# A change to a kernel

A Trainium2 kernel in raw Bass. Each change is traced through the code before it is run; then its result is given, and at the end why.

## The inputs

The reference program's inputs, by name, type and shape:

~~~text
x: float32 [2048, 256]
adj: float32 [2048, 2048]
L0_gnn_W_neigh: float32 [256, 256]
L0_gnn_b_neigh: float32 [256]
L0_gnn_W_self: float32 [256, 256]
L0_gnn_b_self: float32 [256]
L0_ffn_Wg: float32 [256, 8]
L0_ffn_bg: float32 [8]
L0_ffn_W1: float32 [8, 256, 1024]
L0_ffn_b1: float32 [8, 1024]
L0_ffn_W2: float32 [8, 1024, 256]
L0_ffn_b2: float32 [8, 256]
~~~

## The kernel

This version passes the check below. Parts that the changes do not touch are left out, as marked.

~~~python
from contextlib import ExitStack
import concourse.bass as bass
from concourse import mybir
F32 = mybir.dt.float32
F32R = mybir.dt.float32r
BF16 = mybir.dt.bfloat16
I32 = mybir.dt.int32
U32 = mybir.dt.uint32
ALU = mybir.AluOpType
ACT = mybir.ActivationFunctionType
AX = mybir.AxisListType
Rows = bass.IndirectOffsetOnAxis
P = 128
EPS = 1e-5
TOPK = 2
SLOT = 2 * P
NOWHERE = 1 << 20
def gnn_moe_kernel(nc, x, adj_t, wn_t, ws_t, b_neigh, b_self, wg, bg, w12, b1_t, b2, out):
    N, D = x.shape
    E, F = b1_t.shape[0], b1_t.shape[1] * b1_t.shape[2]
    T = N // P
    DC = D // P
    FC = F // P
    G1 = D + 2
    HALF = N // 2
    WW = DC * F + FC * D
    WCH = WW // 4
    SLOTS = (TOPK * N + E * SLOT - 1) // SLOT
    NS = SLOTS + 1
    PAIR_ROWS = E * N + SLOT
    assert T % 2 == 0 and SLOTS % 2 == 1 and DC == 2 and FC % 2 == 0 and WCH == F
    z_rows = nc.dram_tensor("z_rows", (N, D), F32, kind="Internal").ap()
    pairs = nc.dram_tensor("pairs", (PAIR_ROWS, 4), F32, kind="Internal").ap()
    with ExitStack() as ctx:
        def sb(name, shape, dt=F32):
            return ctx.enter_context(nc.sbuf_tensor(name, shape, dt))
        def sem(name):
            return ctx.enter_context(nc.semaphore(name))
        def sems(name, n=2):
            return [sem(f"{name}{j}") for j in range(n)]
        ident = sb("ident", [P, P])
        upper = sb("upper", [P, P], BF16)
        ones = sb("ones", [P, P], BF16)
# ... lines 44 to 49 left out
        bias = sb("bias", [P, D])
        x_sb = sb("x_sb", [P, T, D])
        self_sb = sb("self_sb", [P, T, D])
        stats = sb("stats", [P, T, 6])
        mv = sb("mv", [P, T, 2])
# ... lines 55 to 63 left out
        sm = sb("sm", [P, 16])
        lg = sb("lg", [P, E])
        top = sb("top", [P, 2, 8])
        top_i = sb("top_i", [P, 8], U32)
        hot = sb("hot", [P, TOPK, E])
        hot_pos = sb("hot_pos", [P, TOPK, E])
        mask = sb("mask", [P, E], BF16)
        base0 = sb("base0", [P, E])
        base = sb("base", [P, E])
        pos = sb("pos", [P, E])
        warm = sb("warm", [P, 2])
        slot_i = sb("slot_i", [P, 2, TOPK], I32)
        pair = sb("pair", [P, 2, TOPK, 4])
        fill = sb("fill", [P, PAIR_ROWS // P, 4])
        thr = sb("thr", [1, 8])
        tri = sb("tri", [1, E, E])
        iota_s = sb("iota_s", [1, NS])
        tb8 = sb("tb8", [1, 2, E, E])
        cnt = sb("cnt", [1, 3, E])
# ... lines 83 to 101 left out
        def adj_split(b, part):
            at = T * (G1 + D) + (2 * b + part) * N
            return split[:, at:at + N]
        def w_split(b, part):
            return split[:, (2 * b + part) * WW:(2 * b + part + 1) * WW]
# ... lines 107 to 109 left out
        bank = [ctx.enter_context(nc.psum_tensor(f"bank{j}", [P, 512], F32)) for j in range(8)]
# ... lines 111 to 116 left out
        dve_own = sem("dve_own")
# ... lines 118 to 124 left out
        acc_done, acc_read = sem("acc_done"), sem("acc_read")
        var_ready, std_ready, z_ready = sem("var_ready"), sem("std_ready"), sem("z_ready")
        x1_out, z_out = sems("x1_out"), sems("z_out")
        zt_r_ps, zt_r_sb, logit_ps = sem("zt_r_ps"), sem("zt_r_sb"), sem("logit_ps")
        mask_ready, rank_ps, slot_ready = sem("mask_ready"), sem("rank_ps"), sem("slot_ready")
        route = sem("route")
        place_own = sem("place_own")
        pair_ready = sem("pair_ready")
        pair_out = sems("pair_out")
        table_own = sem("table_own")
        table_ready = sem("table_ready")
        w_in, b_in, pair_in = sems("w_in"), sems("b_in"), sems("pair_in")
        w_hi_ready, w_lo_ready = sem("w_hi_ready"), sem("w_lo_ready")
        z_got = [sems(f"z_got{b}_") for b in range(2)]
        zt_ps, zt_hi_ready, zt_lo_ready = sem("zt_ps"), sem("zt_hi_ready"), sem("zt_lo_ready")
        hid_ps, hid_relu, hid_hi, hid_lo = sem("hid_ps"), sem("hid_relu"), sem("hid_hi"), sem("hid_lo")
        ex_ready, coef_step = sem("ex_ready"), sem("coef_step")
        y_ps, y_biased, y_ready = sem("y_ps"), sem("y_biased"), sem("y_ready")
        y_added = sems("y_added")
        idx_kept = sem("idx_kept")
        passed = {e: sem(f"passed_{e}") for e in ("sp", "pool", "dve")}
        NQ = FC // 2
        RELUS = [2 + 6 * (q // 2) + 4 * (q % 2) for q in range(NQ)]
        CHOICE = 4
        LN2 = 9
        def settle(eng, name):
            eng.sem_inc(passed[name], 1)
        with nc.Block() as block:
            @block.sync
            def _(sp):
                x_v = x.rearrange("(t p) d -> p t d", p=P)
# ... lines 156 to 158 left out
                sp.dma_start(gw_raw[:, :, D:2 * D], ws_t.rearrange("(c p) f -> p c f", p=P)).then_inc(gw_in, 16)
                sp.dma_start(bias_n[:], b_neigh[None, :].to_broadcast([P, D])).then_inc(bias_in, 16)
                sp.dma_start(bias_s[:], b_self[None, :].to_broadcast([P, D])).then_inc(bias_in, 16)
                sp.dma_start(wg_sb[:], wg.rearrange("(c p) e -> p c e", p=P)).then_inc(bias_in, 16)
                sp.dma_start(bg_sb[:], bg[None, :].to_broadcast([P, E])).then_inc(bias_in, 16)
                for b in range(2):
                    sp.dma_start(adj_raw[:, b, :], adj_t[b]).then_inc(adj_in[b], 16)
# ... lines 166 to 168 left out
                sp.dma_start(b1_sb[:, 0, :], b1_t[0]).then_inc(b_in[0], 16)
                sp.dma_start(b2_sb[:, 0, :], b2[0:1, :].to_broadcast([P, D])).then_inc(b_in[0], 16)
                for b in range(2):
                    sp.wait_ge(adj_lo, 2 * b + 2)
                    sp.dma_start(adj_raw[:, b, :], adj_t[2 + b]).then_inc(adj_in[b], 16)
                def store(i, b):
                    sp.wait_ge(z_ready, i + 1)
                    sp.dma_start(out[bass.ds(i * P, P), :], x1[:, b, :]).then_inc(x1_out[b], 16)
                    sp.dma_start(z_rows[bass.ds(i * P, P), :], z[:, b, :]).then_inc(z_out[b], 16)
# ... lines 178 to 184 left out
                def load_pairs(b, at):
                    rows = pairs[bass.ds(at, SLOT), :].rearrange("(j p) w -> p j w", p=P)
                    sp.dma_start(slot_pair[:, b, :, :], rows).then_inc(pair_in[b], 16)
                def first_row(s):
                    return sp.value_load(tab[0:1, 1, bass.ds(s, 1)], min_val=0, max_val=E * N)
                def expert(s):
                    return sp.value_load(tab[0:1, 0, bass.ds(s, 1)], min_val=0, max_val=E - 1)
                def load_weights(b, e):
                    sp.dma_start(w_raw[:, b, :], w12[bass.ds(e, 1)].rearrange("a p n -> (a p) n")).then_inc(w_in[b], 16)
                def hold(s, value):
                    sp.wait_ge(s, value)
                    settle(sp, "sp")
                def ahead(s, b, two=True):
                    if two:
                        hold(w_lo_ready, 4 * s + 4)
# ... lines 200 to 203 left out
                        load_pairs(b, first_row(s + 2))
                    if not isinstance(s, int) or s >= 1:
                        hold(y_biased, s)
                    e = expert(s + 1)
                    sp.dma_start(b1_sb[:, 1 - b, :], b1_t[bass.ds(e, 1)].rearrange("a p n -> (a p) n")).then_inc(b_in[1 - b], 16)
                    sp.dma_start(b2_sb[:, 1 - b, :], b2[bass.ds(e, 1), :].to_broadcast([P, D])).then_inc(b_in[1 - b], 16)
                for c in range(TOPK):
                    sp.wait_ge(pair_out[c], 16 * T)
                load_pairs(0, 0)
                sp.wait_ge(table_ready, 1)
                load_pairs(1, first_row(1))
                load_weights(1, expert(1))
                for s in range(2):
                    ahead(s, s)
# ... lines 218 to 226 left out
            def _(pool):
                pool.memset(ones[:], 1.0).then_inc(ones_ready, 1)
                pool.memset(ident[:], 0.0).then_inc(fill_ready, 1)
                pool.memset(upper[:], 1.0)
# ... lines 231 to 234 left out
                pool.memset(g_hi[:, :, D:D + 1].bitcast(F32), 1.0)
                pool.memset(g_hi[:, :, D + 1:D + 2].bitcast(F32), 0.0)
                pool.iota(thr[:], [[SLOT, 8]], base=0, channel_multiplier=0, allow_small_or_imprecise_dtypes=True)
                pool.iota(iota_s[:], [[1, NS]], base=0, channel_multiplier=0, allow_small_or_imprecise_dtypes=True)
                pool.iota(iota_e[:], [[1, E]], base=0, channel_multiplier=0, allow_small_or_imprecise_dtypes=True)
                pool.iota(base0[:], [[N, E]], base=0, channel_multiplier=0, allow_small_or_imprecise_dtypes=True)
                pool.iota(base[:], [[N, E]], base=0, channel_multiplier=0, allow_small_or_imprecise_dtypes=True)
                pool.iota(tokens[:], [[P, T]], base=0, channel_multiplier=1).then_inc(consts, 1)
                pool.wait_ge(consts, 1)
                pool.memset(fill[:, :, 0:1].bitcast(I32), NOWHERE).then_inc(fill_ready, 1)
                pool.affine_select(ident[:], ident[:], [[-1, P]], ALU.not_equal, 1.0, base=0, channel_multiplier=1)
                pool.affine_select(upper[:], upper[:], [[1, P]], ALU.is_gt, 0.0, base=0, channel_multiplier=-1)
                pool.affine_select(tri[:], tri[:], [[1, E], [-1, E]], ALU.is_ge, 0.0, base=0, channel_multiplier=0)
                pool.memset(thr[:, 0:1], -1.0).then_inc(consts, 1)
                pool.wait_ge(fill_out, 16)
                def scatter(i, b):
                    pool.wait_ge(mask_ready, i + 1)
                    t0 = top[:, b, 0:1]
                    pool.tensor_copy(pair[:, b, :, 0:1].bitcast(I32), tokens[:, None, bass.ds(i, 1)].to_broadcast([P, TOPK, 1]))
                    pool.tensor_tensor(pair[:, b, :, 1], top[:, b, 1:2].to_broadcast([P, TOPK]), t0.to_broadcast([P, TOPK]), ALU.subtract)
                    pool.tensor_tensor(pair[:, b, :, 2], top[:, b, 0:TOPK], t0.to_broadcast([P, TOPK]), ALU.subtract).then_inc(pair_ready, 1)
                    pool.wait_ge(pair_ready, i + 1)
                    pool.wait_ge(slot_ready, i + 1)
                    settle(pool, "pool")
                    for c in range(TOPK):
                        pool.indirect_dma_start(pairs, Rows(slot_i[:, b, c:c + 1], 0), pair[:, b, c, :],
                                                None).then_inc(pair_out[c], 16)
                    for c in range(TOPK):
                        pool.wait_ge(pair_out[c], 16 * i + 16)
                    settle(pool, "pool")
                with pool.Fori(0, T // 2) as k:
                    for b in range(2):
                        scatter(2 * k + b, b)
                for b in range(2):
                    pool.wait_ge(z_out[b], 16 * T // 2)
                    pool.wait_ge(x1_out[b], 16 * T // 2)
                def gather(s, b, k):
                    pool.wait_ge(pair_in[b], 16 * k + 16)
                    if not isinstance(s, int) or s >= 2:
                        pool.wait_ge(zt_ps, s - 1)
                    settle(pool, "pool")
                    for j in range(2):
                        pool.indirect_dma_start(zg[:, b, j, :], None, z_rows, Rows(slot_pair[:, b, j, 0:1].bitcast(I32), 0),
                                                bounds_check=N - 1, oob_is_err=False).then_inc(z_got[b][j], 16)
                def add(s, b):
                    pool.wait_ge(y_ready, 2 * s + 2)
                    settle(pool, "pool")
                    for j in range(2):
                        pool.indirect_dma_start(out, Rows(kept[:, b, j:j + 1], 0), y_c[:, b, j, :], None,
                                                bounds_check=N - 1, oob_is_err=False,
                                                compute_op=ALU.add).then_inc(y_added[j], 16)
                    for j in range(2):
                        pool.wait_ge(y_added[j], 16 * s + 16)
                    settle(pool, "pool")
                def keep(b):
                    pool.tensor_copy(kept[:, b, :, None], slot_pair[:, b, :, 0:1].bitcast(I32)).then_inc(idx_kept, 1)
                for b in range(2):
                    gather(b, b, 0)
                    keep(b)
                def turn(s, b, k, more=True):
                    if more:
                        gather(s + 2, b, k + 1)
                    pool.wait_ge(idx_kept, s + 1)
                    add(s, b)
                    if more:
                        keep(b)
# ... lines 301 to 307 left out
            def _(act):
# ... lines 309 to 312 left out
                act.wait_ge(var_all, 1)
                act.activation(ln[:, 1, :], ln[:, 0, :], ACT.Sqrt).then_inc(std_all, 1)
                def rows_high(i, b):
                    act.wait_ge(ht_ps, i + 1)
                    act.activation(zt[:, 2 * D * b:2 * D * b + D], bank[b][:, 0:D], ACT.Copy).then_inc(ht_hi, 1)
                def features_high(i, b):
                    act.wait_ge(gs_ps, i + 1)
                    act.activation(g_hi[:, bass.ds(i, 1), 0:D], bank[2 + b][:, None, 0:D], ACT.Copy).then_inc(g_hi_ready, 1)
                rows_high(0, 0)
                with act.Fori(0, T // 2 - 1) as k:
# ... lines 323 to 328 left out
                def high(i, b, half, k):
                    act.wait_ge(adj_in[b], 16 * k + 16)
                    cols = slice(half * HALF, half * HALF + HALF)
                    act.activation(adj_split(b, 0)[:, cols], adj_raw[:, b, cols], ACT.Copy).then_inc(adj_hi, 1)
                def root(i):
                    act.wait_ge(var_ready, i + 1)
                    act.activation(sm[:, 4:5], sm[:, 3:4], ACT.Sqrt).then_inc(std_ready, 1)
                def logits_in(i):
                    act.wait_ge(zt_r_ps, i + 1)
                    act.activation(ztf[:], bank[6][:, 0:D], ACT.Copy).then_inc(zt_r_sb, 1)
                for b in range(2):
                    for half in range(2):
                        high(b, b, half, 0)
# ... lines 342 to 361 left out
                def high_w(b, c, k):
                    act.wait_ge(w_in[b], 16 * k + 16)
                    cols = slice(c * WCH, c * WCH + WCH)
                    act.activation(w_split(b, 0)[:, cols], w_raw[:, b, cols], ACT.Copy).then_inc(w_hi_ready, 1)
                def high_z(s):
                    act.wait_ge(zt_ps, s + 1)
                    act.activation(zt[:, 0:2 * D], bank[6][:], ACT.Copy).then_inc(zt_hi_ready, 1)
                def slot(s, b, k, more=True):
                    act.wait_ge(pair_in[b], 16 * k + 16)
                    if not isinstance(s, int) or s >= 1:
# ... lines 372 to 376 left out
                    for q in range(NQ):
# ... lines 378 to 380 left out
                        for c in range(2):
                            act.activation(h_raw[:, q % 2, c * SLOT:c * SLOT + SLOT], bank[2 + q][:, c * SLOT:c * SLOT + SLOT],
                                           ACT.Relu, bias=b1_sb[:, b, 2 * q + c:2 * q + c + 1]).then_inc(hid_relu, 1)
                            if q % 2:
                                act.activation(h_hi[:, 2 * q + c, :], bank[2 + q][:, c * SLOT:c * SLOT + SLOT],
                                               ACT.Relu, bias=b1_sb[:, b, 2 * q + c:2 * q + c + 1]).then_inc(hid_relu, 1)
                        if q == 0 and (not isinstance(s, int) or s >= 1):
                            results(s - 1, 1 - b)
# ... lines 389 to 394 left out
                def results(s, b):
                    act.wait_ge(y_biased, s + 1)
                    act.wait_ge(coef_step, 3 * s + 3)
                    if not isinstance(s, int) or s >= 2:
                        act.wait_ge(y_added[0], 16 * s - 16)
                        act.wait_ge(y_added[1], 16 * s - 16)
                    for j in range(2):
                        act.activation(y_c[:, b, j, :], y_b[:, j * D:j * D + D], ACT.Copy,
                                       scale=coef[:, b, j:j + 1]).then_inc(y_ready, 1)
# ... lines 404 to 415 left out
            def _(dve):
                own = [0]
                def link(ins):
                    own[0] += 1
                    ins.then_inc(dve_own, 1)
                    dve.wait_ge(dve_own, own[0])
                for j in range(4):
                    dve.wait_ge(x_in[j], 16)
# ... lines 424 to 428 left out
                link(last)
                dve.tensor_scalar(ln[:, 0, :], mv[:, :, 1], EPS, None, ALU.add).then_inc(var_all, 1)
                dve.wait_ge(std_all, 1)
                link(dve.reciprocal(ln[:, 1, :], ln[:, 1, :]))
# ... lines 433 to 436 left out
                def normed(i, b):
                    dve.tensor_scalar(hn[:, b, None, :], x_sb[:, bass.ds(i, 1), :], mv[:, bass.ds(i, 1), 0], ln[:, 3, bass.ds(i, 1)],
                                      ALU.subtract, ALU.mult).then_inc(hn_ready, 1)
                normed(0, 0)
                normed(1, 1)
                dve.wait_ge(gw_split, 1)
                dve.tensor_tensor(gw_lo[:], gw_raw[:], gw_hi[:], ALU.subtract).then_inc(gw_split, 1)
                dve.wait_ge(bias_in, 64)
                link(dve.tensor_tensor(bias[:], bias_n[:], bias_s[:], ALU.add))
                def rows_low(i, b, more=True):
                    dve.wait_ge(ht_hi, i + 1)
                    dve.tensor_tensor(zt[:, 2 * D * b + D:2 * D * b + 2 * D], bank[b][:, 0:D], zt[:, 2 * D * b:2 * D * b + D],
                                      ALU.subtract).then_inc(ht_lo, 1)
                    if more:
                        normed(i + 2, b)
                def features(i, b):
                    dve.wait_ge(g_hi_ready, i + 1)
                    dve.tensor_tensor(g_lo[:, bass.ds(i, 1), :], bank[2 + b][:, None, 0:D], g_hi[:, bass.ds(i, 1), 0:D],
                                      ALU.subtract)
                    dve.tensor_tensor(self_sb[:, bass.ds(i, 1), :], bank[2 + b][:, None, D:2 * D], bias[:, None, :],
                                      ALU.add).then_inc(g_done, 1)
                rows_low(0, 0)
                with dve.Fori(0, T // 2 - 2) as k:
# ... lines 460 to 466 left out
                def low(i, b, half, k):
                    dve.wait_ge(adj_hi, 2 * i + half + 1)
                    cols = slice(half * HALF, half * HALF + HALF)
                    dve.tensor_tensor(adj_split(b, 1)[:, cols], adj_raw[:, b, cols], adj_split(b, 0)[:, cols],
                                      ALU.subtract).then_inc(adj_lo, 1)
                first = own[0]
                for b in range(2):
# ... lines 474 to 477 left out
                def pick(i, b, step):
                    if step > 0:
                        dve.wait_ge(route, CHOICE * i + step)
                    if step == 0:
                        dve.wait_ge(logit_ps, i + 1)
                        dve.tensor_tensor(lg[:], bank[7][:, 0:E], bg_sb[:], ALU.add).then_inc(route, 1)
                    if step == 1:
                        if not isinstance(i, int) or i >= 2:
                            dve.wait_ge(pair_ready, i - 1)
                        settle(dve, "dve")
                        dve.max(top[:, b, :], lg[:]).then_inc(route, 1)
                    if step == 2:
                        settle(dve, "dve")
                        dve.max_index(top_i[:], top[:, b, :], lg[:]).then_inc(route, 1)
                    if step == 3:
                        dve.tensor_tensor(hot[:], iota_e[:, None, :].to_broadcast([P, TOPK, E]),
                                          top_i[:, 0:TOPK, None].to_broadcast([P, TOPK, E]), ALU.is_equal).then_inc(route, 1)
                    if step == 4:
                        dve.tensor_tensor(mask[:], hot[:, 0, :], hot[:, 1, :], ALU.add).then_inc(mask_ready, 1)
                def place(i, b, step):
                    if step == 0:
                        dve.wait_ge(rank_ps, i + 1)
                        dve.tensor_tensor(pos[:], bank[5][:, 0:E], base[:], ALU.add).then_inc(place_own, 1)
                    if step == 1:
                        dve.wait_ge(place_own, 2 * i + 1)
                        dve.tensor_tensor(hot_pos[:], hot[:], pos[:, None, :].to_broadcast([P, TOPK, E]), ALU.mult).then_inc(place_own, 1)
                        dve.tensor_tensor(base[:], bank[5][:, E:2 * E], base[:], ALU.add)
                    if step == 2:
                        if not isinstance(i, int) or i >= 2:
                            for c in range(TOPK):
                                dve.wait_ge(pair_out[c], 16 * i - 16)
                        dve.wait_ge(place_own, 2 * i + 2)
                        with nc.allow_low_precision(reason="row numbers, exact in float32 and as integers"):
                            dve.tensor_reduce(slot_i[:, b, :], hot_pos[:], AX.X, ALU.add).then_inc(slot_ready, 1)
                def turn(i, b, k, choose=True, placed=True, lows=True):
                    def after(n, plain=False):
                        dve.wait_ge(dve_own, LN2 * i + first + n)
                        if plain:
                            settle(dve, "dve")
                    dve.wait_ge(acc_done, i + 1)
                    dve.tensor_scalar(sm[:, 0:1], bank[b][:, D:D + 1], EPS, None, ALU.add).then_inc(dve_own, 1)
                    if placed:
                        place(i - 3, 1 - b, 0)
                    after(1)
                    dve.reciprocal(sm[:, 1:2], sm[:, 0:1]).then_inc(dve_own, 1)
                    if placed:
                        place(i - 3, 1 - b, 1)
                    if choose:
                        pick(i - 2, b, 0)
                    after(2)
                    dve.scalar_tensor_tensor(out=xt[:, None, :], in0=bank[b][:, None, 0:D], scalar=sm[:, 1:2],
                                             in1=self_sb[:, bass.ds(i, 1), :], op0=ALU.mult, op1=ALU.add).then_inc(acc_read, 1)
                    if placed:
                        place(i - 3, 1 - b, 2)
                    if choose:
                        pick(i - 2, b, 1)
                    dve.wait_ge(acc_read, i + 1)
                    dve.wait_ge(x1_out[b], 16 * k)
                    dve.wait_ge(z_out[b], 16 * k)
                    dve.scalar_tensor_tensor(out=x1[:, b, None, :], in0=xt[:, None, :], scalar=0.0, in1=x_sb[:, bass.ds(i, 1), :],
                                             op0=ALU.max, op1=ALU.add).then_inc(dve_own, 1)
                    if choose:
                        pick(i - 2, b, 2)
                    if lows:
                        low(i + 2, b, 0, k + 1)
                    after(3)
                    dve.bn_stats(stats[:, 0, :], x1[:, b, :]).then_inc(dve_own, 1)
                    if choose:
                        pick(i - 2, b, 3)
                    after(4, plain=True)
                    dve.bn_aggr(mv[:, 0, :], stats[:, 0, :]).then_inc(dve_own, 1)
                    if choose:
                        pick(i - 2, b, 4)
                    after(5)
                    dve.tensor_scalar(sm[:, 3:4], mv[:, 0, 1:2], EPS, None, ALU.add).then_inc(var_ready, 1)
                    if lows:
                        low(i + 2, b, 1, k + 1)
                    dve.wait_ge(std_ready, i + 1)
                    dve.reciprocal(sm[:, 5:6], sm[:, 4:5]).then_inc(dve_own, 1)
                    after(6)
                    dve.scalar_tensor_tensor(out=sm[:, 6:7], in0=sm[:, 5:6], scalar=sm[:, 3:4], in1=sm[:, 5:6],
                                             op0=ALU.mult, op1=ALU.mult).then_inc(dve_own, 1)
                    after(7)
                    dve.tensor_scalar(sm[:, 7:8], sm[:, 6:7], -0.5, 1.5, ALU.mult, ALU.add).then_inc(dve_own, 1)
                    after(8)
                    dve.tensor_tensor(sm[:, 8:9], sm[:, 5:6], sm[:, 7:8], ALU.mult).then_inc(dve_own, 1)
                    after(9)
                    dve.tensor_scalar(z[:, b, :], x1[:, b, :], mv[:, 0, 0:1], sm[:, 8:9], ALU.subtract,
                                      ALU.mult).then_inc(z_ready, 1)
                for i in range(4):
                    turn(i, i % 2, i // 2, choose=i >= 2, placed=i >= 3)
                with dve.Fori(2, T // 2 - 1) as k:
                    for b in range(2):
                        turn(2 * k + b, b, k)
                for i in (T - 2, T - 1):
                    turn(i, i % 2, T // 2 - 1, lows=False)
                for i in (T - 3, T - 2, T - 1):
                    if i > T - 3:
                        for step in range(5):
                            pick(i, i % 2, step)
                    for step in range(3):
                        place(i, i % 2, step)
                tn = [0]
                def tlink(ins):
                    tn[0] += 1
                    ins.then_inc(table_own, 1)
                    dve.wait_ge(table_own, tn[0])
                r0 = slice(0, 1)
                dve.wait_ge(slot_ready, T)
                tlink(dve.tensor_tensor(cnt[:, 0, :], base[r0, :], base0[r0, :], ALU.subtract))
                tlink(dve.tensor_tensor(tb8[:, 0], cnt[:, 0, :, None].to_broadcast([1, E, E]), thr[:, None, :].to_broadcast([1, E, 8]), ALU.is_gt))
                tlink(dve.tensor_reduce(cnt[:, 1, :], tb8[:, 0], AX.X, ALU.add))
                tlink(dve.tensor_tensor(tb8[:, 1], tri[:], cnt[:, 1, None, :].to_broadcast([1, E, E]), ALU.mult))
                tlink(dve.tensor_reduce(cnt[:, 2, :], tb8[:, 1], AX.X, ALU.add))
                tlink(dve.tensor_tensor(ge[:, 0], iota_s[:, :, None].to_broadcast([1, NS, E]), cnt[:, 2, None, :].to_broadcast([1, NS, E]), ALU.is_ge))
                dve.tensor_reduce(tab_f[:, 0, :], ge[:, 0], AX.X, ALU.add)
# ... lines 594 to 599 left out
                dve.tensor_scalar(tab[:, 0, :], tab_f[:, 0, :], float(E - 1), None, ALU.min)
                dve.tensor_scalar(tab[:, 1, :], tab_f[:, 3, :], float(E * N), None, ALU.min).then_inc(table_ready, 1)
                def low_w(b, c, s):
                    dve.wait_ge(w_hi_ready, 4 * s + c + 1)
                    cols = slice(c * WCH, c * WCH + WCH)
                    dve.tensor_tensor(w_split(b, 1)[:, cols], w_raw[:, b, cols], w_split(b, 0)[:, cols],
                                      ALU.subtract).then_inc(w_lo_ready, 1)
                def low_z(s):
                    dve.wait_ge(zt_hi_ready, s + 1)
                    dve.tensor_tensor(zt[:, 2 * D:4 * D], bank[6][:], zt[:, 0:2 * D], ALU.subtract).then_inc(zt_lo_ready, 1)
                def slot(s, b, k, more=True):
                    dve.wait_ge(ex_ready, s + 1)
                    if not isinstance(s, int) or s >= 2:
                        dve.wait_ge(y_ready, 2 * s - 2)
                    dve.tensor_scalar(den[:], ex[:, :, 0], 1.0, None, ALU.add).then_inc(coef_step, 1)
                    dve.wait_ge(coef_step, 3 * s + 1)
                    dve.reciprocal(den[:], den[:]).then_inc(coef_step, 1)
                    dve.wait_ge(coef_step, 3 * s + 2)
                    dve.tensor_tensor(coef[:, b, :], den[:], ex[:, :, 1], ALU.mult).then_inc(coef_step, 1)
                    for q in range(NQ):
                        dve.wait_ge(hid_relu, RELUS[-1] * s + RELUS[q])
# ... lines 621 to 625 left out
                        dve.tensor_tensor(h_lo[:, 2 * q:2 * q + 2, :].rearrange("p a t -> p (a t)"), raw, hi,
                                          ALU.subtract).then_inc(hid_lo, 1)
                    if more:
                        low_w(1 - b, 0, s + 1)
# ... lines 630 to 636 left out
                    dve.tensor_tensor(y_b[:].rearrange("p (j d) -> p j d", j=2), bank[b][:].rearrange("p (j d) -> p j d", j=2),
                                      b2_sb[:, b, None, :].to_broadcast([P, 2, D]), ALU.add).then_inc(y_biased, 1)
                for c in range(4):
                    low_w(0, c, 0)
# ... lines 641 to 648 left out
            def _(pe):
                pe.wait_ge(consts, 2)
                def rows_t(i, b):
                    pe.wait_ge(hn_ready, i + 1)
                    if not isinstance(i, int) or i >= 2:
                        pe.wait_ge(ht_lo, i - 1)
                    for c in range(DC):
                        last = pe.transpose(bank[b][:, c * P:c * P + P], hn[:, b, c * P:c * P + P], ident[:])
                    last.then_inc(ht_ps, 1)
                def products(out_ap, terms):
                    for n, (o, w, m) in enumerate(terms):
                        last = pe.matmul(o, w, m, start=(n == 0), stop=(n == len(terms) - 1), skip_group_check=True)
                    return last
                def features(i, b):
                    pe.wait_ge(ht_lo, i + 1)
                    if not isinstance(i, int) or i >= 2:
                        pe.wait_ge(g_done, i - 1)
                    hi, lo = zt[:, 2 * D * b:2 * D * b + D], zt[:, 2 * D * b + D:2 * D * b + 2 * D]
                    terms = []
                    for c in range(DC):
                        cc = slice(c * P, c * P + P)
                        terms += [(bank[2 + b][:], hi[:, cc], gw_hi[:, c, :]), (bank[2 + b][:], hi[:, cc], gw_lo[:, c, :]),
                                  (bank[2 + b][:], lo[:, cc], gw_hi[:, c, :])]
                    products(None, terms).then_inc(gs_ps, 1)
                pe.wait_ge(gw_split, 2)
                rows_t(0, 0)
# ... lines 675 to 682 left out
                for i in (T - 2, T - 1):
                    features(i, i % 2)
                def aggregate(b, j0, j1):
                    hi, lo = adj_split(b, 0), adj_split(b, 1)
                    for j in range(j0, j1):
                        jj = slice(j * P, j * P + P)
                        pe.matmul(bank[b][:, 0:G1], hi[:, jj], g_hi[:, j, :], start=(j == 0), stop=False, skip_group_check=True)
                        pe.matmul(bank[b][:, 0:D], hi[:, jj], g_lo[:, j, :], start=False, stop=False, skip_group_check=True)
                        last = pe.matmul(bank[b][:, 0:G1], lo[:, jj], g_hi[:, j, :], start=False, stop=(j == T - 1),
                                         skip_group_check=True)
                    return last
                def transpose_z(i, b):
                    pe.wait_ge(z_ready, i + 1)
                    if not isinstance(i, int) or i >= 1:
                        pe.wait_ge(zt_r_sb, i)
                    for c in range(DC):
                        last = pe.transpose(bank[6][:, c * P:c * P + P], z[:, b, c * P:c * P + P], ident[:])
                    last.then_inc(zt_r_ps, 1)
                def logits(i):
                    pe.wait_ge(zt_r_sb, i + 1)
                    if not isinstance(i, int) or i >= 1:
                        pe.wait_ge(mask_ready, i)
                    for c in range(DC):
                        last = pe.matmul(bank[7][:, 0:E], ztf[:, c * P:c * P + P], wg_sb[:, c, :], start=(c == 0), stop=(c == DC - 1))
                    last.then_inc(logit_ps, 1)
                def ranks(i):
                    pe.wait_ge(mask_ready, i + 1)
                    if not isinstance(i, int) or i >= 1:
                        pe.wait_ge(slot_ready, i)
                    pe.matmul(bank[5][:, 0:E], upper[:], mask[:], start=True, stop=True)
                    pe.matmul(bank[5][:, E:2 * E], ones[:], mask[:], start=True, stop=True).then_inc(rank_ps, 1)
                def tile(i, b, back=3):
                    pe.wait_ge(adj_lo, 2 * i + 1)
                    if back >= 2:
                        pe.wait_ge(acc_read, i - 1)
                    aggregate(b, 0, T // 4)
                    if back >= 2:
                        transpose_z(i - 2, b)
                    aggregate(b, T // 4, T // 2)
                    pe.wait_ge(adj_lo, 2 * i + 2)
                    if back >= 2:
                        logits(i - 2)
                    aggregate(b, T // 2, 3 * T // 4)
                    if back >= 3:
                        ranks(i - 3)
                    aggregate(b, 3 * T // 4, T).then_inc(acc_done, 1)
                pe.wait_ge(g_done, T)
                for i in range(4):
                    tile(i, i % 2, back=i)
                with pe.Fori(2, T // 2) as k:
                    for b in range(2):
                        tile(2 * k + b, b)
                transpose_z(T - 2, 0)
                logits(T - 2)
                ranks(T - 3)
                transpose_z(T - 1, 1)
                ranks(T - 2)
                logits(T - 1)
                ranks(T - 1)
                def transpose_slot(s, b, k):
                    for j in range(2):
                        pe.wait_ge(z_got[b][j], 16 * k + 16)
                    if not isinstance(s, int) or s >= 1:
                        pe.wait_ge(zt_lo_ready, s)
                    for j in range(2):
                        for c in range(DC):
                            last = pe.transpose(bank[6][:, c * SLOT + j * P:c * SLOT + j * P + P], zg[:, b, j, c * P:c * P + P], ident[:])
                    last.then_inc(zt_ps, 1)
                def slot(s, b, k, more=True):
                    w_hi, w_lo = w_split(b, 0), w_split(b, 1)
                    z_hi, z_lo = zt[:, 0:2 * D], zt[:, 2 * D:4 * D]
# ... lines 754 to 790 left out
def kernel(x, adj, L0_gnn_W_neigh, L0_gnn_b_neigh, L0_gnn_W_self, L0_gnn_b_self, L0_ffn_Wg, L0_ffn_bg,
# ... lines 792 to 814 left out
    for name, a in arrays.items():
        arrays[name] = a = np.ascontiguousarray(a)
        args[name] = nc.dram_tensor(name, a.shape, mybir.dt.from_np(a.dtype), kind="ExternalInput").ap()
    out = nc.dram_tensor("out", x.shape, F32, kind="ExternalOutput").ap()
# ... lines 819 to 821 left out
~~~

## The check

Each version is built for the chip and then run in the instruction-level simulator with its race detector on. The run must end, and the outputs must be finite and agree with the reference within bounds. A version can fail by a data race, a semaphore race, a deadlock, NaN or inf, wrong values, a read of memory that it has not written, or a refusal by the build. The simulator fills memory that was never written with NaN and refuses most reads of bytes that still belong to an earlier tile.

## Change 1, to the kernel above

~~~diff
--- before.py
+++ after.py
@@ -67,10 +67,11 @@
         top_i = sb("top_i", [P, 8], U32)
         hot = sb("hot", [P, TOPK, E])
         hot_pos = sb("hot_pos", [P, TOPK, E])
-        mask = sb("mask", [P, E], BF16)
+        mask = sb("mask", [P, 2, E], BF16)
+        others = sb("others", [P, P], BF16)
+        first_rows = sb("first_rows", [P, E], BF16)
         base0 = sb("base0", [P, E])
-        base = sb("base", [P, E])
-        pos = sb("pos", [P, E])
+        eps = sb("eps", [P, 1])
         warm = sb("warm", [P, 2])
         slot_i = sb("slot_i", [P, 2, TOPK], I32)
         pair = sb("pair", [P, 2, TOPK, 4])
@@ -128,9 +129,9 @@
         zt_r_ps, zt_r_sb, logit_ps = sem("zt_r_ps"), sem("zt_r_sb"), sem("logit_ps")
         mask_ready, rank_ps, slot_ready = sem("mask_ready"), sem("rank_ps"), sem("slot_ready")
         route = sem("route")
-        place_own = sem("place_own")
+        hot_used = sem("hot_used")
         pair_ready = sem("pair_ready")
-        pair_out = sems("pair_out")
+        pair_out = [sems(f"pair_out{b}_") for b in range(2)]
         table_own = sem("table_own")
         table_ready = sem("table_ready")
         w_in, b_in, pair_in = sems("w_in"), sems("b_in"), sems("pair_in")
@@ -146,7 +147,7 @@
         NQ = FC // 2
         RELUS = [2 + 6 * (q // 2) + 4 * (q % 2) for q in range(NQ)]
         CHOICE = 4
-        LN2 = 9
+        LN2 = 8
         def settle(eng, name):
             eng.sem_inc(passed[name], 1)
         with nc.Block() as block:
@@ -207,8 +208,9 @@
                     e = expert(s + 1)
                     sp.dma_start(b1_sb[:, 1 - b, :], b1_t[bass.ds(e, 1)].rearrange("a p n -> (a p) n")).then_inc(b_in[1 - b], 16)
                     sp.dma_start(b2_sb[:, 1 - b, :], b2[bass.ds(e, 1), :].to_broadcast([P, D])).then_inc(b_in[1 - b], 16)
-                for c in range(TOPK):
-                    sp.wait_ge(pair_out[c], 16 * T)
+                for b in range(2):
+                    for c in range(TOPK):
+                        sp.wait_ge(pair_out[b][c], 16 * T // 2)
                 load_pairs(0, 0)
                 sp.wait_ge(table_ready, 1)
                 load_pairs(1, first_row(1))
@@ -238,16 +240,19 @@
                 pool.iota(iota_s[:], [[1, NS]], base=0, channel_multiplier=0, allow_small_or_imprecise_dtypes=True)
                 pool.iota(iota_e[:], [[1, E]], base=0, channel_multiplier=0, allow_small_or_imprecise_dtypes=True)
                 pool.iota(base0[:], [[N, E]], base=0, channel_multiplier=0, allow_small_or_imprecise_dtypes=True)
-                pool.iota(base[:], [[N, E]], base=0, channel_multiplier=0, allow_small_or_imprecise_dtypes=True)
+                pool.iota(first_rows[:], [[N // P, E]], base=0, channel_multiplier=0, allow_small_or_imprecise_dtypes=True)
+                pool.memset(others[:], 1.0)
+                pool.memset(eps[:], EPS)
                 pool.iota(tokens[:], [[P, T]], base=0, channel_multiplier=1).then_inc(consts, 1)
                 pool.wait_ge(consts, 1)
                 pool.memset(fill[:, :, 0:1].bitcast(I32), NOWHERE).then_inc(fill_ready, 1)
                 pool.affine_select(ident[:], ident[:], [[-1, P]], ALU.not_equal, 1.0, base=0, channel_multiplier=1)
                 pool.affine_select(upper[:], upper[:], [[1, P]], ALU.is_gt, 0.0, base=0, channel_multiplier=-1)
+                pool.affine_select(others[:], others[:], [[-1, P]], ALU.is_ge, 0.0, base=0, channel_multiplier=1)
                 pool.affine_select(tri[:], tri[:], [[1, E], [-1, E]], ALU.is_ge, 0.0, base=0, channel_multiplier=0)
                 pool.memset(thr[:, 0:1], -1.0).then_inc(consts, 1)
                 pool.wait_ge(fill_out, 16)
-                def scatter(i, b):
+                def scatter(i, b, k):
                     pool.wait_ge(mask_ready, i + 1)
                     t0 = top[:, b, 0:1]
                     pool.tensor_copy(pair[:, b, :, 0:1].bitcast(I32), tokens[:, None, bass.ds(i, 1)].to_broadcast([P, TOPK, 1]))
@@ -255,16 +260,15 @@
                     pool.tensor_tensor(pair[:, b, :, 2], top[:, b, 0:TOPK], t0.to_broadcast([P, TOPK]), ALU.subtract).then_inc(pair_ready, 1)
                     pool.wait_ge(pair_ready, i + 1)
                     pool.wait_ge(slot_ready, i + 1)
+                    for c in range(TOPK):
+                        pool.wait_ge(pair_out[b][c], 16 * k)
                     settle(pool, "pool")
                     for c in range(TOPK):
                         pool.indirect_dma_start(pairs, Rows(slot_i[:, b, c:c + 1], 0), pair[:, b, c, :],
-                                                None).then_inc(pair_out[c], 16)
-                    for c in range(TOPK):
-                        pool.wait_ge(pair_out[c], 16 * i + 16)
-                    settle(pool, "pool")
+                                                None).then_inc(pair_out[b][c], 16)
                 with pool.Fori(0, T // 2) as k:
                     for b in range(2):
-                        scatter(2 * k + b, b)
+                        scatter(2 * k + b, b, k)
                 for b in range(2):
                     pool.wait_ge(z_out[b], 16 * T // 2)
                     pool.wait_ge(x1_out[b], 16 * T // 2)
@@ -332,7 +336,7 @@
                     act.activation(adj_split(b, 0)[:, cols], adj_raw[:, b, cols], ACT.Copy).then_inc(adj_hi, 1)
                 def root(i):
                     act.wait_ge(var_ready, i + 1)
-                    act.activation(sm[:, 4:5], sm[:, 3:4], ACT.Sqrt).then_inc(std_ready, 1)
+                    act.activation(sm[:, 4:5], mv[:, 0, 1:2], ACT.Sqrt, bias=eps[:]).then_inc(std_ready, 1)
                 def logits_in(i):
                     act.wait_ge(zt_r_ps, i + 1)
                     act.activation(ztf[:], bank[6][:, 0:D], ACT.Copy).then_inc(zt_r_sb, 1)
@@ -493,20 +497,17 @@
                         dve.tensor_tensor(hot[:], iota_e[:, None, :].to_broadcast([P, TOPK, E]),
                                           top_i[:, 0:TOPK, None].to_broadcast([P, TOPK, E]), ALU.is_equal).then_inc(route, 1)
                     if step == 4:
-                        dve.tensor_tensor(mask[:], hot[:, 0, :], hot[:, 1, :], ALU.add).then_inc(mask_ready, 1)
-                def place(i, b, step):
+                        dve.tensor_tensor(mask[:, b, :], hot[:, 0, :], hot[:, 1, :], ALU.add).then_inc(mask_ready, 1)
+                def place(i, b, k, step):
                     if step == 0:
                         dve.wait_ge(rank_ps, i + 1)
-                        dve.tensor_tensor(pos[:], bank[5][:, 0:E], base[:], ALU.add).then_inc(place_own, 1)
+                        dve.tensor_tensor(hot_pos[:], hot[:], bank[5][:, None, 0:E].to_broadcast([P, TOPK, E]),
+                                          ALU.mult).then_inc(hot_used, 1)
                     if step == 1:
-                        dve.wait_ge(place_own, 2 * i + 1)
-                        dve.tensor_tensor(hot_pos[:], hot[:], pos[:, None, :].to_broadcast([P, TOPK, E]), ALU.mult).then_inc(place_own, 1)
-                        dve.tensor_tensor(base[:], bank[5][:, E:2 * E], base[:], ALU.add)
-                    if step == 2:
                         if not isinstance(i, int) or i >= 2:
                             for c in range(TOPK):
-                                dve.wait_ge(pair_out[c], 16 * i - 16)
-                        dve.wait_ge(place_own, 2 * i + 2)
+                                dve.wait_ge(pair_out[b][c], 16 * k)
+                        dve.wait_ge(hot_used, i + 1)
                         with nc.allow_low_precision(reason="row numbers, exact in float32 and as integers"):
                             dve.tensor_reduce(slot_i[:, b, :], hot_pos[:], AX.X, ALU.add).then_inc(slot_ready, 1)
                 def turn(i, b, k, choose=True, placed=True, lows=True):
@@ -517,18 +518,16 @@
                     dve.wait_ge(acc_done, i + 1)
                     dve.tensor_scalar(sm[:, 0:1], bank[b][:, D:D + 1], EPS, None, ALU.add).then_inc(dve_own, 1)
                     if placed:
-                        place(i - 3, 1 - b, 0)
+                        place(i - 3, 1 - b, k + b - 2, 0)
                     after(1)
                     dve.reciprocal(sm[:, 1:2], sm[:, 0:1]).then_inc(dve_own, 1)
-                    if placed:
-                        place(i - 3, 1 - b, 1)
                     if choose:
                         pick(i - 2, b, 0)
                     after(2)
                     dve.scalar_tensor_tensor(out=xt[:, None, :], in0=bank[b][:, None, 0:D], scalar=sm[:, 1:2],
                                              in1=self_sb[:, bass.ds(i, 1), :], op0=ALU.mult, op1=ALU.add).then_inc(acc_read, 1)
                     if placed:
-                        place(i - 3, 1 - b, 2)
+                        place(i - 3, 1 - b, k + b - 2, 1)
                     if choose:
                         pick(i - 2, b, 1)
                     dve.wait_ge(acc_read, i + 1)
@@ -545,23 +544,23 @@
                     if choose:
                         pick(i - 2, b, 3)
                     after(4, plain=True)
-                    dve.bn_aggr(mv[:, 0, :], stats[:, 0, :]).then_inc(dve_own, 1)
+                    dve.bn_aggr(mv[:, 0, :], stats[:, 0, :]).then_inc(var_ready, 1)
                     if choose:
                         pick(i - 2, b, 4)
-                    after(5)
-                    dve.tensor_scalar(sm[:, 3:4], mv[:, 0, 1:2], EPS, None, ALU.add).then_inc(var_ready, 1)
                     if lows:
                         low(i + 2, b, 1, k + 1)
                     dve.wait_ge(std_ready, i + 1)
                     dve.reciprocal(sm[:, 5:6], sm[:, 4:5]).then_inc(dve_own, 1)
+                    after(5)
+                    dve.scalar_tensor_tensor(out=sm[:, 6:7], in0=sm[:, 5:6], scalar=-0.5, in1=sm[:, 5:6],
+                                             op0=ALU.mult, op1=ALU.mult).then_inc(dve_own, 1)
                     after(6)
-                    dve.scalar_tensor_tensor(out=sm[:, 6:7], in0=sm[:, 5:6], scalar=sm[:, 3:4], in1=sm[:, 5:6],
-                                             op0=ALU.mult, op1=ALU.mult).then_inc(dve_own, 1)
+                    dve.scalar_tensor_tensor(out=sm[:, 7:8], in0=mv[:, 0, 1:2], scalar=EPS, in1=sm[:, 6:7],
+                                             op0=ALU.add, op1=ALU.mult).then_inc(dve_own, 1)
                     after(7)
-                    dve.tensor_scalar(sm[:, 7:8], sm[:, 6:7], -0.5, 1.5, ALU.mult, ALU.add).then_inc(dve_own, 1)
+                    dve.scalar_tensor_tensor(out=sm[:, 8:9], in0=sm[:, 7:8], scalar=1.5, in1=sm[:, 5:6],
+                                             op0=ALU.add, op1=ALU.mult).then_inc(dve_own, 1)
                     after(8)
-                    dve.tensor_tensor(sm[:, 8:9], sm[:, 5:6], sm[:, 7:8], ALU.mult).then_inc(dve_own, 1)
-                    after(9)
                     dve.tensor_scalar(z[:, b, :], x1[:, b, :], mv[:, 0, 0:1], sm[:, 8:9], ALU.subtract,
                                       ALU.mult).then_inc(z_ready, 1)
                 for i in range(4):
@@ -575,16 +574,16 @@
                     if i > T - 3:
                         for step in range(5):
                             pick(i, i % 2, step)
-                    for step in range(3):
-                        place(i, i % 2, step)
+                    for step in range(2):
+                        place(i, i % 2, i // 2, step)
                 tn = [0]
                 def tlink(ins):
                     tn[0] += 1
                     ins.then_inc(table_own, 1)
                     dve.wait_ge(table_own, tn[0])
                 r0 = slice(0, 1)
-                dve.wait_ge(slot_ready, T)
-                tlink(dve.tensor_tensor(cnt[:, 0, :], base[r0, :], base0[r0, :], ALU.subtract))
+                dve.wait_ge(rank_ps, T + 1)
+                tlink(dve.tensor_tensor(cnt[:, 0, :], bank[5][r0, 0:E], base0[r0, :], ALU.subtract))
                 tlink(dve.tensor_tensor(tb8[:, 0], cnt[:, 0, :, None].to_broadcast([1, E, E]), thr[:, None, :].to_broadcast([1, E, 8]), ALU.is_gt))
                 tlink(dve.tensor_reduce(cnt[:, 1, :], tb8[:, 0], AX.X, ALU.add))
                 tlink(dve.tensor_tensor(tb8[:, 1], tri[:], cnt[:, 1, None, :].to_broadcast([1, E, E]), ALU.mult))
@@ -705,26 +704,29 @@
                     for c in range(DC):
                         last = pe.matmul(bank[7][:, 0:E], ztf[:, c * P:c * P + P], wg_sb[:, c, :], start=(c == 0), stop=(c == DC - 1))
                     last.then_inc(logit_ps, 1)
-                def ranks(i):
+                def ranks(i, b):
+                    if isinstance(i, int) and i == 0:
+                        pe.matmul(bank[5][:, 0:E], ones[:], first_rows[:], start=True, stop=True, skip_group_check=True)
+                    else:
+                        pe.wait_ge(hot_used, i)
+                        pe.matmul(bank[5][:, 0:E], others[:], mask[:, 1 - b, :], start=False, stop=True, skip_group_check=True)
                     pe.wait_ge(mask_ready, i + 1)
-                    if not isinstance(i, int) or i >= 1:
-                        pe.wait_ge(slot_ready, i)
-                    pe.matmul(bank[5][:, 0:E], upper[:], mask[:], start=True, stop=True)
-                    pe.matmul(bank[5][:, E:2 * E], ones[:], mask[:], start=True, stop=True).then_inc(rank_ps, 1)
+                    pe.matmul(bank[5][:, 0:E], upper[:], mask[:, b, :], start=False, stop=True,
+                              skip_group_check=True).then_inc(rank_ps, 1)
                 def tile(i, b, back=3):
                     pe.wait_ge(adj_lo, 2 * i + 1)
                     if back >= 2:
                         pe.wait_ge(acc_read, i - 1)
                     aggregate(b, 0, T // 4)
-                    if back >= 2:
-                        transpose_z(i - 2, b)
+                    if back >= 3:
+                        ranks(i - 3, 1 - b)
                     aggregate(b, T // 4, T // 2)
                     pe.wait_ge(adj_lo, 2 * i + 2)
                     if back >= 2:
+                        transpose_z(i - 2, b)
+                    aggregate(b, T // 2, 3 * T // 4)
+                    if back >= 2:
                         logits(i - 2)
-                    aggregate(b, T // 2, 3 * T // 4)
-                    if back >= 3:
-                        ranks(i - 3)
                     aggregate(b, 3 * T // 4, T).then_inc(acc_done, 1)
                 pe.wait_ge(g_done, T)
                 for i in range(4):
@@ -733,12 +735,15 @@
                     for b in range(2):
                         tile(2 * k + b, b)
                 transpose_z(T - 2, 0)
+                ranks(T - 3, 1)
                 logits(T - 2)
-                ranks(T - 3)
                 transpose_z(T - 1, 1)
-                ranks(T - 2)
                 logits(T - 1)
-                ranks(T - 1)
+                ranks(T - 2, 0)
+                ranks(T - 1, 1)
+                pe.wait_ge(hot_used, T)
+                pe.matmul(bank[5][:, 0:E], others[:], mask[:, 1, :], start=False, stop=True,
+                          skip_group_check=True).then_inc(rank_ps, 1)
                 def transpose_slot(s, b, k):
                     for j in range(2):
                         pe.wait_ge(z_got[b][j], 16 * k + 16)
~~~

### Trace

1. The hunks, in order.
 - Buffers: `mask` gains two slots. `others`, `first_rows` and `eps` are new. `base` and `pos` go.
 - Semaphores: `place_own` becomes `hot_used`, `pair_out` becomes `pair_out[b][c]`, and `LN2` goes from 9 to 8.
 - SP waits on four `pair_out` semaphores before `load_pairs`.
 - Pool fills the three new constants. `scatter(i, b, k)` loses its closing waits and gains `pair_out[b][c] >= 16*k` before its DMAs.
 - ACT `root` reads `mv` with `bias=eps[:]`.
 - DVE `pick` step 4 writes `mask[:, b]`. `place` has two steps and reads bank 5 directly. The variance chain is recast. The table reads bank 5 after `rank_ps >= T + 1`.
 - PE `ranks` accumulates in bank 5, `tile` is reordered, and the tail gains a final matmul.

2. Do the bank 5 values come out right? `ranks(0)` issues `start=True` with `ones` against `first_rows`. The sum over 128 partitions of (N/P)·e is N·e, the old `base`. `upper` keeps m > k, and `others` keeps k >= m, its exact complement. After `upper`·mask(0), the DVE reads N·e plus the rank within the tile. `ranks(1)` adds `others`·mask(0), completing the count of tile 0, then `upper`·mask(1). The final matmul adds `others`·mask(T-1) from slot 1, and T is even. By the Trainium skill's PSUM page, a matmul without first_mm adds where the written bit is set. The first matmul sets it over 0:E, and no printed matmul starts again in bank 5 meanwhile. The values agree.

3. Can PE write bank 5 while DVE reads it? `ranks(i)` first waits `hot_used >= i`, incremented by the `hot_pos` multiply of tile i-1, the only DVE read there. DVE waits `rank_ps >= i + 1`. For the table, `rank_ps` reaches T+1 only after the last matmul. PE's later writes to bank 5 in the slot phase lie in omitted lines, but the low weight parts, which DVE issues after the table, come between. No conflict is seen.

4. Is `mask[:, b]` overwritten early? mask(i) replaces mask(i-2), whose last reader is `ranks(i-1)`. `turn(i+2)` calls `place(i-1, ..., 0)`, which waits `rank_ps >= i`, before `pick(i, b, 4)`. Matmuls complete in program order, so both reads are over. `hot` is read by that same multiply, and `place` step 1 waits for `hot_used` before `pick` step 3 rewrites it. `hot_pos` is rewritten only a turn later, after waits on later DVE instructions.

5. Do the own-counts hold? The increments of `dve_own` in a turn are sm0, the reciprocal, x1, bn_stats, the second reciprocal, sm6, sm7 and sm8. That is eight, equal to `LN2`, and `after(5)` to `after(8)` name the last four. `bn_aggr` carries `var_ready`. ACT waits for it and DVE waits `std_ready` before reading `mv`. The algebra is r·(1.5 - 0.5·r²·(var+EPS)), unchanged. `eps` is filled before the `consts` increment, which PE awaits before any `acc_done`, so it precedes `root`.

6. Does the k argument match? `turn(3)` has b=1, k=1 and gives `place(0, 0, 0)`. `turn(4)` has b=0, k=2 and gives `place(1, 1, 0)`. `turn(5)` gives `place(2, 0, 1)`, which waits `pair_out[0][c] >= 16`, the DMA of tile 0. That protects `slot_i[:, 0]`. In the tail `i // 2` is right as well. Pool waits 16·k on each semaphore before reusing it, so just one DMA per semaphore is in flight and no count mixes two.

7. Can PE and DVE block each other? In the tail, `logits(T-1)` needs `mask_ready >= T-1`. That needs `logits(T-2)` and `ranks(T-3)`, both issued earlier. `ranks(T-2)` needs `hot_used >= T-2` from `place(T-3, ..., 0)`. In a middle trip, `ranks(i-3)` needs mask(i-3) from `turn(i-1)`, which needs only tile i-1. No cycle is found.

8. The removed block in `scatter` was `wait_ge(pair_out[c], 16 * i + 16)`. It held Pool until the DMAs of tile i had finished reading `pair[:, b]` and `slot_i[:, b]`. Where is `pair` protected now? For i=2, b=0, k=1 the Pool order is: wait `mask_ready >= 3`; `tensor_copy(pair[:, 0, :, 0:1])`; two `tensor_tensor` writes to `pair[:, 0, :, 1]` and `pair[:, 0, :, 2]`; then waits for `pair_ready` and `slot_ready`; only then `pair_out[0][c] >= 16`. The new wait stands after the writes. The source of the tile 0 DMAs is `pair[:, 0, c, :]`, the same bytes.

9. Could another wait supply that order before the writes? Scatter 1 waited `pair_out[1][c] >= 0`, which says nothing. `mask_ready >= 3` comes from `pick(2, 0, 4)` in `turn(4)`. Before it, that turn ran `place(1, 1, 0, 1)`, whose wait is `pair_out[1][c] >= 0`. The DVE wait on `pair_out[0][c] >= 16` comes with `place(2, 0, 1, 1)` in `turn(5)`, after mask 2 is signalled. `pick(2, 0, 1)` waits `pair_ready`, which covers Pool's writes and not the DMA. `x1_out` and `z_out` belong to SP's DMAs.

10. A middle trip, i=10: mask 10 is signalled in `turn(12)`, whose `place(9)` waits for the DMA of tile 7. Scatter 9 on Pool also waited for tile 7. Tile 8's DMA, the reader of `pair[:, 0]`, is covered by neither. Could Pool's queue order it? The skill's DMA page gives the completion semaphore as the order available, since the transfer runs on other engines after issue. So the write in tile i and the read of tile i-2 are unordered for every i >= 2.

11. Remaining places: scatters of neighbouring tiles go to distinct rows of `pairs`, and SP waits for all four semaphores at 8·T increments each before loading. `slot_i` and `top` stay covered. The iota into BF16 carries the imprecise-dtype flag, and its multiples of N/P are small.

12. Weighing: the arithmetic, the PSUM order and the counts hold. The one fault is that Pool rewrites `pair[:, b]` before waiting on `pair_out[b]`, with no other path ordering it after the earlier DMA's read. A detector that follows orders should report it even if timing usually leaves a gap and values stay right. Forecast: a data race on `pair`, first possible at tile 2.

Verdict before the run: it fails with a data race (chance of passing: 6 in 100).

### Result

The version failed with a data race.

~~~text
RaceCondition: Single-core race (core 0)
WRITE(pair) without proper synchronization with prior op READ(pair) that updates pair_out0_0 to 16, but this WRITE only waited on pair_out0_0 >= 0. The prior op is SDMA packets on SWDGE queue 0 (qPoolDynamic) engines 0,1,2,3,4,5,6,7,8,9,10,11,12,13,14,15 (#0 on engine 0).
Prior Instruction I-580 :  PL DMACopy out=[dt.float32@pairs_set:[[4, 16640], [1, 4]]] in=[dt.float32@pair_set:[[16, 128], [1, 4]], dt.int32@slot_i_set:[[4, 128], [1, 1]], R[Pool_last_index_578]] queue=qPoolDynamic mode=Copy oob_is_err=True cce_op=AluOpType.bypass single_packet=False ant_dge_precooked=False  update:S[pair_out0_0]+=16
Current Instruction I-564 :  PL TensorCopy out=[dt.int32@pair_set:[[16, 128], [4, 2]]] in=[dt.int32@tokens_set:R[Pool_tmp_567][[16, 128], [0, 2], [1, 1]]] 
~~~

## Trying a fix

Steps 8 to 10 already found this fault. I-564 is the `tensor_copy` into `pair` in `scatter`, with `pair_out0_0` waited only to 0. I-580 is the earlier tile's DMA, which read `pair` and lifts that count to 16. The repair moves the `16 * k` wait, for both `c`, ahead of all three writes.

~~~diff
--- before.py
+++ after.py
@@ -255,4 +255,7 @@
                 def scatter(i, b, k):
                     pool.wait_ge(mask_ready, i + 1)
+                    for c in range(TOPK):
+                        pool.wait_ge(pair_out[b][c], 16 * k)
+                    settle(pool, "pool")
                     t0 = top[:, b, 0:1]
                     pool.tensor_copy(pair[:, b, :, 0:1].bitcast(I32), tokens[:, None, bass.ds(i, 1)].to_broadcast([P, TOPK, 1]))
@@ -261,6 +264,4 @@
                     pool.wait_ge(pair_ready, i + 1)
                     pool.wait_ge(slot_ready, i + 1)
-                    for c in range(TOPK):
-                        pool.wait_ge(pair_out[b][c], 16 * k)
                     settle(pool, "pool")
                     for c in range(TOPK):
~~~

At tile i the k earlier DMAs on each semaphore of slot b are complete before Pool rewrites `pair[:, b]`. They were issued earlier by Pool itself, so the wait adds no cycle, and it still precedes the next increments. Scatters of neighbouring tiles may still overlap, as the change intended. The remaining risk is a second fault hidden by the early stop, in the bank 5 accumulation, the whole-tensor view of `pairs` or the left-out lines; the trace supports the first. Chance of passing: 84 in 100.

The patched version passed the check.

The run confirms that no race on `pair` is left and that no second fault shows in the check; the patched version was not run on a chip. The patch cures the fault: the wait keeps its count and only moves ahead of the writes. It gives up no legal overlap, since neighbouring tiles' scatters may still be in flight together.

## Why change 1 failed

The deciding rule is the Trainium skill's DMA page: transfers run on engines apart from the issuer, and the completion semaphore is the ordering an author has. In the original kernel, `pool.wait_ge(pair_out[c], 16 * i + 16)` at the end of each scatter protected these writes. A chip is exposed too: a late source read could send tile 2's token and scores to tile 0's rows. How often that would happen was not run.

The trace in hindsight. Steps 8 to 10 decided it. The zeros in step 9 are waits on `pair_out[1]`, so they are not the zero of the message, which belongs to `pair_out[0]`. Recounted: tile 10's mask follows a wait for 64 on `pair_out[1]`, four DMAs ending at tile 7, so tile 8's read is uncovered; a turn makes eight `dve_own` increments; `place(2, 0, 1, 1)` falls in `turn(5)`. Step 3's statement on later bank 5 use leans on left-out slot lines. The patched version leaves the bank 5 accumulation, `LN2 = 8`, the `k + b - 2` arguments and the PE order as they were, so those doubts are settled for the check.

To carry over. When a closing DMA-completion wait is removed so that double-buffered transfers overlap, check that its replacement stands before the first write to the bytes that the earlier DMA reads, and not merely before the next DMA is issued.
